# Reordered matmuls of the per-chunk output and state step (`hop_o`) in the gated delta attention, with a new PE semaphore and a changed release of `Us`

A Trainium2 kernel in raw Bass, reviewed for correctness before it was run.

## The reference

~~~python
import numpy as np
import jax
import jax.numpy as jnp
def _softmax(x, axis=-1):
    return jax.nn.softmax(x, axis=axis)
def _gelu(x):
    return jax.nn.gelu(x, approximate=True)
def _silu(x):
    return jax.nn.silu(x)
def _sigmoid(x):
    return jax.nn.sigmoid(x)
def _layernorm(x, axis=-1, eps=1e-05):
    m = jnp.mean(x, axis=axis, keepdims=True)
    v = jnp.var(x, axis=axis, keepdims=True)
    return (x - m) / jnp.sqrt(v + eps)
def _scatter_add(tgt, idx, src, axis=0):
    return tgt.at[idx].add(src)
def _segment_sum(src, seg, n):
    return jax.ops.segment_sum(src, seg, n)
kernel_name = 'mk_seq_preln_d1_jaxref_r4_95ad8f'
def setup_inputs(seed: int=0):
    np.random.seed(seed)
    _w = jnp.asarray
    def _L0_attn_setup():
        import jax, jax.numpy as jnp
        import numpy as np
        B, T, D = (4, 512, 512)
        H = 8
        DK = D // H
        DV = D // H
        KCONV = 4
        L2_EPS = 1e-06
        RMS_EPS = 1e-05
        def short_conv_silu(x, w):
            t = x.shape[1]
            xp = jnp.pad(x, ((0, 0), (KCONV - 1, 0), (0, 0)))
            y = sum((xp[:, i:i + t, :] * w[:, i] for i in range(KCONV)))
            return jax.nn.silu(y)
        def l2norm(x):
            return x * jax.lax.rsqrt(jnp.sum(x * x, axis=-1, keepdims=True) + L2_EPS)
        def delta_rule(q, k, v, beta):
            q = q * q.shape[-1] ** (-0.5)
            qt = jnp.swapaxes(q, 0, 1)
            kt = jnp.swapaxes(k, 0, 1)
            vt = jnp.swapaxes(v, 0, 1)
            bt = jnp.swapaxes(beta, 0, 1)
            def step(S, inp):
                q_, k_, v_, b_ = inp
                u = b_[..., None] * (v_ - jnp.einsum('bhk,bhkv->bhv', k_, S))
                S = S + jnp.einsum('bhk,bhv->bhkv', k_, u)
                o = jnp.einsum('bhk,bhkv->bhv', q_, S)
                return (S, o)
            S0 = jnp.zeros((q.shape[0], q.shape[2], q.shape[3], v.shape[3]), q.dtype)
            _, o = jax.lax.scan(step, S0, (qt, kt, vt, bt))
            return jnp.swapaxes(o, 0, 1)
        key = jax.random.key(seed)
        ks = jax.random.split(key, 10)
        w = 0.02
        return {'hidden_states': jax.random.normal(ks[0], (B, T, D), jnp.float32), 'Wq': jax.random.normal(ks[1], (D, D), jnp.float32) * w, 'Wk': jax.random.normal(ks[2], (D, D), jnp.float32) * w, 'Wv': jax.random.normal(ks[3], (D, D), jnp.float32) * w, 'Wb': jax.random.normal(ks[4], (D, H), jnp.float32) * w, 'conv_q': jax.random.normal(ks[5], (D, KCONV), jnp.float32) * 0.3, 'conv_k': jax.random.normal(ks[6], (D, KCONV), jnp.float32) * 0.3, 'conv_v': jax.random.normal(ks[7], (D, KCONV), jnp.float32) * 0.3, 'norm_w': jnp.ones((DV,), jnp.float32), 'Wo': jax.random.normal(ks[8], (D, D), jnp.float32) * w}
    _L0_attn_in = _L0_attn_setup()
    def _L0_ffn_setup():
        import jax, jax.numpy as jnp
        import numpy as np
        H = 512
        I = 352
        E = 16
        G = 4
        TOPK_GROUP = 2
        K = 4
        SI = 2 * I
        SCALE = 1.0
        NORM = True
        B, S = (4, 128)
        def _swiglu(h):
            g, u = jnp.split(h, 2, axis=-1)
            return jax.nn.silu(g) * u
        def _combine_weights(xt, gate_w):
            T = xt.shape[0]
            scores = jax.nn.softmax(xt @ gate_w.T, axis=-1)
            group_scores = scores.reshape(T, G, E // G).max(axis=-1)
            _, gidx = jax.lax.top_k(group_scores, TOPK_GROUP)
            gmask = jnp.zeros((T, G), bool).at[jnp.arange(T)[:, None], gidx].set(True)
            emask = jnp.repeat(gmask, E // G, axis=1)
            masked = jnp.where(emask, scores, 0.0)
            w, eidx = jax.lax.top_k(masked, K)
            if NORM:
                w = w / (w.sum(-1, keepdims=True) + 1e-20)
            w = w * SCALE
            return jnp.zeros((T, E), xt.dtype).at[jnp.arange(T)[:, None], eidx].add(w)
        key = jax.random.key(seed)
        ks = jax.random.split(key, 6)
        sc = lambda fan_in: 1.0 / np.sqrt(fan_in)
        return {'x': jax.random.normal(ks[0], (B, S, H), jnp.float32), 'gate_w': jax.random.normal(ks[1], (E, H), jnp.float32) * sc(H), 'expert_up_w': jax.random.normal(ks[2], (E, 2 * I, H), jnp.float32) * sc(H), 'expert_down_w': jax.random.normal(ks[3], (E, H, I), jnp.float32) * sc(I), 'shared_up_w': jax.random.normal(ks[4], (2 * SI, H), jnp.float32) * sc(H), 'shared_down_w': jax.random.normal(ks[5], (H, SI), jnp.float32) * sc(SI)}
    _L0_ffn_in = _L0_ffn_setup()
    _d = {'L0_attn_hidden_states': _L0_attn_in['hidden_states'], 'L0_attn_Wq': _L0_attn_in['Wq'], 'L0_attn_Wk': _L0_attn_in['Wk'], 'L0_attn_Wv': _L0_attn_in['Wv'], 'L0_attn_Wb': _L0_attn_in['Wb'], 'L0_attn_conv_q': _L0_attn_in['conv_q'], 'L0_attn_conv_k': _L0_attn_in['conv_k'], 'L0_attn_conv_v': _L0_attn_in['conv_v'], 'L0_attn_norm_w': _L0_attn_in['norm_w'], 'L0_attn_Wo': _L0_attn_in['Wo'], 'L0_ffn_gate_w': _L0_ffn_in['gate_w'], 'L0_ffn_expert_up_w': _L0_ffn_in['expert_up_w'], 'L0_ffn_expert_down_w': _L0_ffn_in['expert_down_w'], 'L0_ffn_shared_up_w': _L0_ffn_in['shared_up_w'], 'L0_ffn_shared_down_w': _L0_ffn_in['shared_down_w']}
    _x0 = _d['L0_attn_hidden_states']
    _d['L0_attn_hidden_states'] = jax.random.normal(jax.random.fold_in(jax.random.key(seed), 1), (1, 2048, 512), dtype=_x0.dtype)
    del _x0
    return _d
def reference(L0_attn_hidden_states, L0_attn_Wq, L0_attn_Wk, L0_attn_Wv, L0_attn_Wb, L0_attn_conv_q, L0_attn_conv_k, L0_attn_conv_v, L0_attn_norm_w, L0_attn_Wo, L0_ffn_gate_w, L0_ffn_expert_up_w, L0_ffn_expert_down_w, L0_ffn_shared_up_w, L0_ffn_shared_down_w):
    def _L0_attn_ref(hidden_states, Wq, Wk, Wv, Wb, conv_q, conv_k, conv_v, norm_w, Wo):
        import jax, jax.numpy as jnp
        import numpy as np
        B, T, D = (4, 512, 512)
        H = 8
        DK = D // H
        DV = D // H
        KCONV = 4
        L2_EPS = 1e-06
        RMS_EPS = 1e-05
        def short_conv_silu(x, w):
            t = x.shape[1]
            xp = jnp.pad(x, ((0, 0), (KCONV - 1, 0), (0, 0)))
            y = sum((xp[:, i:i + t, :] * w[:, i] for i in range(KCONV)))
            return jax.nn.silu(y)
        def l2norm(x):
            return x * jax.lax.rsqrt(jnp.sum(x * x, axis=-1, keepdims=True) + L2_EPS)
        def delta_rule(q, k, v, beta):
            q = q * q.shape[-1] ** (-0.5)
            qt = jnp.swapaxes(q, 0, 1)
            kt = jnp.swapaxes(k, 0, 1)
            vt = jnp.swapaxes(v, 0, 1)
            bt = jnp.swapaxes(beta, 0, 1)
            def step(S, inp):
                q_, k_, v_, b_ = inp
                u = b_[..., None] * (v_ - jnp.einsum('bhk,bhkv->bhv', k_, S))
                S = S + jnp.einsum('bhk,bhv->bhkv', k_, u)
                o = jnp.einsum('bhk,bhkv->bhv', q_, S)
                return (S, o)
            S0 = jnp.zeros((q.shape[0], q.shape[2], q.shape[3], v.shape[3]), q.dtype)
            _, o = jax.lax.scan(step, S0, (qt, kt, vt, bt))
            return jnp.swapaxes(o, 0, 1)
        x = hidden_states
        q = short_conv_silu(x @ Wq, conv_q)
        k = short_conv_silu(x @ Wk, conv_k)
        v = short_conv_silu(x @ Wv, conv_v)
        b, t = (x.shape[0], x.shape[1])
        q = q.reshape(b, t, H, DK)
        k = k.reshape(b, t, H, DK)
        v = v.reshape(b, t, H, DV)
        q = l2norm(q)
        k = l2norm(k)
        beta = jax.nn.sigmoid(x @ Wb)
        o = delta_rule(q, k, v, beta)
        o = o * jax.lax.rsqrt(jnp.mean(o * o, axis=-1, keepdims=True) + RMS_EPS) * norm_w
        o = o.reshape(b, t, H * DV)
        return o @ Wo
    def _L0_ffn_ref(x, gate_w, expert_up_w, expert_down_w, shared_up_w, shared_down_w):
        import jax, jax.numpy as jnp
        import numpy as np
        H = 512
        I = 352
        E = 16
        G = 4
        TOPK_GROUP = 2
        K = 4
        SI = 2 * I
        SCALE = 1.0
        NORM = True
        B, S = (4, 128)
        def _swiglu(h):
            g, u = jnp.split(h, 2, axis=-1)
            return jax.nn.silu(g) * u
        def _combine_weights(xt, gate_w):
            T = xt.shape[0]
            scores = jax.nn.softmax(xt @ gate_w.T, axis=-1)
            group_scores = scores.reshape(T, G, E // G).max(axis=-1)
            _, gidx = jax.lax.top_k(group_scores, TOPK_GROUP)
            gmask = jnp.zeros((T, G), bool).at[jnp.arange(T)[:, None], gidx].set(True)
            emask = jnp.repeat(gmask, E // G, axis=1)
            masked = jnp.where(emask, scores, 0.0)
            w, eidx = jax.lax.top_k(masked, K)
            if NORM:
                w = w / (w.sum(-1, keepdims=True) + 1e-20)
            w = w * SCALE
            return jnp.zeros((T, E), xt.dtype).at[jnp.arange(T)[:, None], eidx].add(w)
        Bq, Sq, _ = x.shape
        xt = x.reshape(-1, H)
        cw = _combine_weights(xt, gate_w)
        out = jnp.zeros_like(xt)
        for e in range(E):
            a = _swiglu(xt @ expert_up_w[e].T)
            out = out + cw[:, e:e + 1] * (a @ expert_down_w[e].T)
        out = out + _swiglu(xt @ shared_up_w.T) @ shared_down_w.T
        return out.reshape(Bq, Sq, H)
    x = L0_attn_hidden_states
    x = x + _L0_attn_ref(_layernorm(x, axis=-1), L0_attn_Wq, L0_attn_Wk, L0_attn_Wv, L0_attn_Wb, L0_attn_conv_q, L0_attn_conv_k, L0_attn_conv_v, L0_attn_norm_w, L0_attn_Wo)
    x = x + _L0_ffn_ref(_layernorm(x, axis=-1), L0_ffn_gate_w, L0_ffn_expert_up_w, L0_ffn_expert_down_w, L0_ffn_shared_up_w, L0_ffn_shared_down_w)
    return x
_drawn_inputs = setup_inputs
def setup_inputs(seed=0):
    import zlib
    import numpy as np
    out = dict(_drawn_inputs(seed))
    spreads = {'L0_attn_norm_w': (1.0, 0.2)}
    factors = {}
    for name, (base, spread) in spreads.items():
        noise = np.random.default_rng([zlib.crc32(name.encode()), seed]).standard_normal(out[name].shape)
        drawn = base * np.exp(spread * noise) if base else spread * noise
        out[name] = jnp.asarray(drawn.astype(out[name].dtype))
    for name, factor in factors.items():
        out[name] = (out[name] * factor).astype(out[name].dtype)
    return out
~~~

## The kernel before

This version failed with a data race:

~~~text
PsumBankConflict: PSUM bank conflict (core 0): PE WRITE(pC) and the earlier PE WRITE(pC) both use PSUM bank 7, partitions 0-31, and nothing orders them: the earlier instruction is PE instruction #452 and engine PE is only synchronized with PE instructions through #430. PSUM collision: two Tensor Engine matmuls from different row tiles (stationary operands at SBUF partitions 64 and 0, tiling mode 64x64) write the same PSUM bank quadrant (partitions 0-63 and 0-63) without ordering. The PE array runs different row tiles of one tiling mode concurrently; on trn2 this is NRT error 1004 (PSUM_COLLISION) at 4 or more fp32 columns per matmul and silently wrong sums at 1-2 columns. Order the two with a semaphore wait, or put them on different banks. (neuron-cc's scheduler fences such pairs, in a pass concourse does not run; Tile serializes the accesses to each PSUM bank.)
Prior Instruction I-3247 :  PE Matmult out=[dt.float32@pC_set+512:[[1024, 64], [1, 64]]] in=[dt.float32@S_set+16384:[[256, 64], [1, 64]], dt.float32@kq0_set+132096:[[2048, 64], [1, 64]]] start_tensor_calc=True stop_tensor_calc=False tile_size=(64, 64) tile_position=(64, 0) 
Current Instruction I-3249 :  PE Matmult out=[dt.float32@pC_set+512:[[1024, 64], [1, 64]]] in=[dt.float32@Us_set+256:[[512, 64], [1, 64]], dt.float32@PT0_set+256:[[512, 64], [1, 64]]] start_tensor_calc=False stop_tensor_calc=True tile_size=(64, 64) tile_position=(0, 0) 
~~~

Parts that the change does not touch are left out, as marked.

~~~python
from contextlib import ExitStack
import concourse.bass as bass
from concourse import mybir
F32 = mybir.dt.float32
I32 = mybir.dt.int32
ALU = mybir.AluOpType
ACT = mybir.ActivationFunctionType
AX = mybir.AxisListType
P = 128
T, D = 2048, 512
H, DH = 8, 64
NT = T // P
DC = D // P
HH = H // 2
TAPS = 4
HALO = TAPS - 1
E = 16
LN_EPS, L2_EPS, RMS_EPS = 1e-5, 1e-6, 1e-5
I = 352
IC = [P, P, I - 2 * P]
UPW = DC * 2 * I
DNW = len(IC) * D
# ... lines 23 to 28 left out
PAIRS = NT // 2
PW = 2 * P
C = 64
HB = C // 2
SLOTS = 6
FIRST, LAST = -8, NT + 3
KQ_RING, KT_RING, VH_RING, NP_RING, TT_RING, ACC_RING = 4, 7, 5, 6, 4, 6
KEEP = 10
FRONT_W = DC * D * 3 + 3 * DC * (HALO + PW) + 2 * D + 2 * DC * PW + ACC_RING * PW + DC * PW + 2 * HB * HB
SHARED_W = 2 * (UPW + DNW)
assert SHARED_W + NT * D <= FRONT_W
def least(eng, sem, n):
    if n > 0:
        eng.wait_ge(sem, n)
def attention(nc, es, x_d, wq_d, wk_d, wv_d, wb_d, cq_d, ck_d, cv_d, nw_d, wo_d, gw_d, wup_d, wdn_d, region, xall, wsh,
              s_wsh, lg, acc_d, x2n_d, xs_d):
    def sb(name, shape, dt=F32):
        return es.enter_context(nc.sbuf_tensor(name, shape, dt))
    def sem(name):
        return es.enter_context(nc.semaphore(name))
    def dram(name, shape):
        return nc.dram_tensor(name, shape, F32, kind="Internal").ap()
# ... lines 51 to 56 left out
        taken[0] += size
        if len(shape) == 2:
            return ap.rearrange("p (a b) -> p a b", b=shape[1])
        if len(shape) == 3:
            return ap.rearrange("p (a b c) -> p a b c", b=shape[1], c=shape[2])
        return ap
    w3 = carve(3, DC, D)
    raw = carve(3 * DC, HALO + PW)
    xin = [carve(D) for _ in range(2)]
    xnT = [carve(DC, PW) for _ in range(2)]
    acc = [carve(PW) for _ in range(ACC_RING)]
    vT = carve(DC, PW)
    LA = [carve(HB * HB) for _ in range(2)]
    assert taken[0] <= FRONT_W
    ident, causal = sb("ident", [P, P]), sb("causal", [P, C])
    zeros, nhalf = sb("zeros", [P, P]), sb("nhalf", [P, 16])
    wb, cw, nw = sb("wb", [P, DC, H]), sb("cw", [P, 3 * DC, TAPS]), sb("nw", [P, 1])
    wo, gw = sb("wo", [P, DC, D]), sb("gw", [P, DC, E])
    st1, mv1 = sb("st1", [P, 2, 6]), sb("mv1", [P, 2, 2])
    r1, nm1 = sb("r1", [P, 2]), sb("nm1", [P, 2])
    kq = [sb(f"kq{i}", [P, 2 * DC, PW]) for i in range(KQ_RING)]
    ktok = [sb(f"ktok{i}", [P, D]) for i in range(KT_RING)]
    sq = [sb(f"sq{i}", [P, D]) for i in range(2)]
    th, sk, rk, hb, ssq = (sb(n, [P, 2 * H]) for n in ("th", "sk", "rk", "hb", "ssq"))
    sqk = [sb(f"sqk{i}", [P, 2 * H]) for i in range(2)]
    ng = [sb(f"ng{i}", [P, 2 * H]) for i in range(4)]
    qe = [sb(f"qe{i}", [P, 2 * H]) for i in range(4)]
    vh = [sb(f"vh{i}", [P, D]) for i in range(VH_RING)]
    NP = [sb(f"NP{i}", [P, H * C]) for i in range(NP_RING)]
    TT = [sb(f"TT{i}", [P, H * C]) for i in range(TT_RING)]
    PT = [sb(f"PT{i}", [P, H * C]) for i in range(2)]
    LX, LT = sb("LX", [P, HB * HB]), sb("LT", [P, HB * HB])
    pa, pb, zc = sb("prod_a", [P, 1024]), sb("prod_b", [P, 1024]), sb("zc", [P, 256])
    Wt = sb("Wt", [P, H * HB])
    Rs, Us, S = sb("Rs", [P, D]), sb("Us", [P, D]), sb("S", [P, HH * DH])
    osb, osq = [sb(f"osb{i}", [P, D]) for i in range(2)], sb("osq", [P, D])
    so, ro = sb("so", [P, H]), sb("ro", [P, H])
    oT = sb("oT", [P, DC, P])
    x2r, x2n = [sb(f"x2r{i}", [P, D]) for i in range(2)], [sb(f"x2n{i}", [P, D]) for i in range(2)]
    st2, mv2, r2, nm2 = sb("st2", [P, 6]), sb("mv2", [P, 2]), sb("r2", [P, 1]), sb("nm2", [P, 1])
    x2g = sb("x2g", [P, DC, P])
    nd_d = dram("gram_blocks", (NT, 4 * H, HB * HB))
    vd_d, td_d = dram("inverse_turned", (DC, P, HB * HB)), dram("inverse_rows", (DC, P, HB * HB))
    def bank(name, n=1):
        return es.enter_context(nc.psum_tensor(name, [P, n, D], F32))
    pProj, pS, pT0, pT1, pG, pC = bank("pProj"), bank("pS"), bank("pT0"), bank("pT1"), bank("pG", 2), bank("pC", 2)
    s_xl, s_no, s_la, s_x2l, s_x2s, s_xns, s_xk = ([sem(f"{n}{i}") for i in range(2)] for n in (
        "x_loaded", "gram_stored", "gram_lanes", "x_again", "x2_stored", "x2n_stored", "x2n_kept"))
    s_tt = [sem(f"inverse_loaded{i}") for i in range(TT_RING)]
    s_w3 = [sem(f"proj_w_loaded{i}") for i in range(3)]
    (s_wload, s_wo, s_const, s_zero, s_init, s_S0, s_zS, s_wos, s_zeroed, s_vo, s_back) = (sem(n) for n in (
        "w_loaded", "wo_loaded", "consts", "zeros_ready", "tables_ready", "S_started", "S_psum_zero", "wo_scaled",
        "slots_zeroed", "inverse_stored", "x2n_back"))
    (s_st1, s_r1, s_xn, s_xTp, s_xnT, s_bp, s_th, s_proj, s_raw, s_halo, s_conv, s_silu, s_ktp, s_ktc, s_ksq, s_kss,
     s_qtp, s_qsq, s_qss, s_vtp, s_vh, s_coef, s_qe, s_G, s_N, s_Pp, s_PT, s_I, s_Wp, s_W, s_Xp, s_X, s_TT,
     s_Rp, s_R, s_Up, s_U, s_Op, s_O, s_Sp, s_S, s_osq, s_so, s_on, s_oTp, s_oT, s_yp, s_x2, s_st2, s_r2, s_x2n,
     s_x2Tp, s_x2g, s_lgp, s_lg, c_dve, c_pool, c_conv) = (sem(n) for n in (
         "ln1_stats", "ln1_rstd", "xn_ready", "xnT_psum", "xnT_ready", "beta_psum", "tanh_done", "proj_psum", "raw_ready",
         "halo_ready", "conv_done", "silu_done", "k_tok_psum", "k_tok_ready", "k_squared", "k_sums",
         "q_tok_psum", "q_squared", "q_sums", "v_tok_psum", "v_ready", "coefs", "q_coefs", "gram_psum", "gram_scaled",
         "P_psum", "P_ready", "inverse_done", "W_psum", "W_ready", "X_psum", "X_ready", "TT_scaled",
         "R_psum", "R_ready", "U_psum", "U_ready", "O_psum", "O_ready", "S_psum", "S_ready", "o_squared", "o_sums",
         "on_ready", "oT_psum", "oT_ready", "y_psum", "x2_ready", "ln2_stats", "ln2_rstd", "x2n_ready",
         "x2nT_psum", "x2nT_ready", "logit_psum", "logits_ready", "dve_chain", "pool_chain", "conv_chain"))
    def pair_ok(p):
        return 0 <= p < PAIRS
    def tile_ok(t):
        return 0 <= t < NT
    def capped(t):
        return max(0, min(t, NT))
    def tok(t, c=None):
        lo = P * (t % 2) + (0 if c is None else C * c)
        return slice(lo, lo + (P if c is None else C))
    def half(f):
        return slice(DH * f, DH * f + DH)
    def cols(n, w=DH):
        return slice(n * w, n * w + w)
    def by_head(ap):
        return ap.rearrange("p (h d) -> p h d", d=DH)
    def by_half(ap):
        return ap.rearrange("p (n f d) -> p f n d", f=2, d=DH)
    def half_major(ap):
        return ap.rearrange("p (f n d) -> p f n d", f=2, d=DH)
    def two_banks(ps, rows=slice(0, P)):
        return ps[rows, :, 0:HH * DH].rearrange("p f (n d) -> p f n d", d=DH)
    def heads_of(ap, t, w=DH):
        one = ap[:, H * (t % 2):H * (t % 2) + H]
        return one.rearrange("p (n f) -> p f n", f=2).unsqueeze(3).to_broadcast([P, 2, HH, w])
    def quads(ap):
        return ap.rearrange("p (c n) -> p c n", n=P)
    def block_rows(ap, b):
        return ap[HB * b:HB * b + HB, :].rearrange("p (g n) -> p g n", n=C)
    def grid(buf, off, *dims):
        whole = buf[:, :] if len(buf.shape) == 2 else buf
        return bass.AP(whole.tensor, whole.offset + off, [list(whole.ap[0])] + [list(d) for d in dims])
    with nc.Block() as block:
        @block.sync
        def _(sp):
            xv = x_d.rearrange("b (t p) d -> (b t) p d", p=P)
            av, nv = acc_d.rearrange("(t p) d -> t p d", p=P), x2n_d.rearrange("(t p) d -> t p d", p=P)
            rows = xs_d.rearrange("(q p) (c n) -> q p c n", p=P, n=P)
            zeroed = [0]
            def load_x(t):
                least(sp, s_xTp, t - 1)
                sp.dma_start(xin[t % 2][:, :], xv[t]).then_inc(s_xl[t % 2], 16)
            def store_gram(t):
                sp.wait_ge(s_N, t + 1)
                for b in range(4):
                    lane = nd_d[t][H * b:H * b + H, :].rearrange("g (i k) -> i g k", k=HB)
                    sp.dma_start(lane, block_rows(NP[t % NP_RING], b)[:, :, HB * (b % 2):HB * (b % 2) + HB])\
                        .then_inc(s_no[t % 2], 16)
            def load_lanes(t):
                b = t // 4
                sp.wait_ge(s_no[t % 2], 64 * (t // 2 + 1))
                least(sp, s_I, b - 1)
                sp.dma_start(LA[b % 2][4 * H * (t % 4):4 * H * (t % 4) + 4 * H, :], nd_d[t]).then_inc(s_la[b % 2], 16)
            def store_inverse(b):
                sp.wait_ge(s_I, b + 1)
                sp.dma_start(vd_d[b], LX[:, :]).then_inc(s_vo, 16)
                sp.dma_start(td_d[b], LT[:, :]).then_inc(s_vo, 16)
# ... lines 177 to 266 left out
        def _(pool):
            links = [0]
            def link(ins):
                ins.then_inc(c_pool, 1)
                links[0] += 1
                pool.wait_ge(c_pool, links[0])
            pool.memset(ident[:, :], 0.0).then_inc(s_const, 1)
            pool.memset(causal[:, :], 1.0).then_inc(s_const, 1)
# ... lines 275 to 280 left out
            for c in range(2):
                link(pool.affine_select(out=causal[cols(c, C), :], in_=causal[cols(c, C), :], compare_op=ALU.is_ge, fill=0.0,
                                        base=0, pattern=[[1, C]], channel_multiplier=-1))
            pool.memset(nhalf[:, :], -0.5).then_inc(s_const, 1)
# ... lines 285 to 357 left out
        def _(act):
            def make_xn(t):
                act.wait_ge(s_r1, t // 2 + 1)
                act.activation(xin[t % 2][:, :], xin[t % 2][:, :], ACT.Identity, bias=nm1[:, t % 2:t % 2 + 1],
                               scale=r1[:, t % 2:t % 2 + 1]).then_inc(s_xn, 1)
            def xnT_copy(t):
                p = t // 2
                act.wait_ge(s_xTp, t + 1)
                least(act, s_proj, 3 * DC * (p - 1))
                least(act, s_bp, p - 1)
                act.activation(xnT[p % 2][:, :, tok(t)], quads(pT0[:, 0, :]), ACT.Copy).then_inc(s_xnT, 1)
            def tanh(p):
                act.wait_ge(s_bp, p + 1)
                least(act, s_coef, 2 * p)
                act.activation(th[:, :], pT0[:, 0, 0:2 * H], ACT.Tanh, scale=0.5).then_inc(s_th, 1)
            def raw_copy(g):
                p, i = divmod(g, 3 * DC)
                at = DC * (1, 2, 0)[i // DC] + i % DC
                act.wait_ge(s_proj, g + 1)
                act.wait_ge(s_halo, 3 * p + i // DC + 1)
                least(act, s_silu, g - ACC_RING + 1)
                act.activation(raw[:, at, HALO:], pProj[:, 0, 0:PW], ACT.Copy).then_inc(s_raw, 1)
                act.activation(acc[g % ACC_RING], pProj[:, 0, 0:PW], ACT.Copy, scale=cw[:, at, TAPS - 1:TAPS])\
                   .then_inc(s_raw, 1)
            def silu(g):
                p, i = divmod(g, 3 * DC)
                act.wait_ge(s_conv, g + 1)
                if i // DC == 1:
                    least(act, s_vtp, 2 * p)
                    out = vT[:, i % DC, :]
                else:
                    least(act, s_Op, 2 * (2 * (p - KQ_RING) + 2))
                    out = kq[p % KQ_RING][:, i % DC + (DC if i >= 2 * DC else 0), :]
                act.activation(out, acc[g % ACC_RING], ACT.Silu).then_inc(s_silu, 1)
            def k_rows(t):
                act.wait_ge(s_ktp, t + 1)
                least(act, s_Sp, 2 * (t - KT_RING) + 2)
                least(act, s_qss, t - 1)
                act.activation(ktok[t % KT_RING][:, :], pT0[:, 0, :], ACT.Copy).then_inc(s_ktc, 1)
                act.activation(sq[t % 2][:, :], pT0[:, 0, :], ACT.Square).then_inc(s_ksq, 1)
            def q_squares(t):
                act.wait_ge(s_qtp, t + 1)
                act.wait_ge(s_kss, t + 1)
                act.activation(sq[t % 2][:, :], pT0[:, 0, :], ACT.Square).then_inc(s_qsq, 1)
            def w_copy(t):
                act.wait_ge(s_Wp, t + 1)
                least(act, s_Xp, t)
                for c in range(2):
                    r = slice(C * c, C * c + HB)
                    act.activation(Wt[r, :], pT1[r, 0, 0:H * HB], ACT.Copy).then_inc(s_W, 1)
            def x_copy(t):
                act.wait_ge(s_Xp, t + 1)
                for c in range(2):
                    r = slice(C * c, C * c + HB)
                    act.activation(TT[t % TT_RING][r, :].rearrange("p (g n) -> p g n", n=C)[:, :, HB:C],
                                   pT1[r, 0, 0:H * HB].rearrange("p (g n) -> p g n", n=HB), ACT.Copy).then_inc(s_X, 1)
            def u_copy(t, c):
                act.wait_ge(s_Up, 2 * t + c + 1)
                least(act, s_Sp, 2 * t + c - 1)
                r = cols(c, C)
                act.activation(Us[r, :].rearrange("p (f m) -> p f m", f=2), pC[r, :, 0:HH * DH], ACT.Copy).then_inc(s_U, 1)
            def s_copy(t, c):
                act.wait_ge(s_Sp, 2 * t + c + 1)
                act.activation(S[:, :], pS[:, 0, 0:HH * DH], ACT.Copy).then_inc(s_S, 1)
            def o_copy(t, c):
                act.wait_ge(s_Op, 2 * t + c + 1)
                least(act, s_oTp, t - 1)
                r = cols(c, C)
                act.activation(by_half(osb[t % 2][r, :]), two_banks(pC, r), ACT.Copy).then_inc(s_O, 1)
            def o_square(t):
                act.wait_ge(s_O, 2 * t + 2)
                least(act, s_so, t)
                act.activation(osq[:, :], osb[t % 2][:, :], ACT.Square).then_inc(s_osq, 1)
            def oT_copy(t):
                act.wait_ge(s_oTp, t + 1)
                least(act, s_yp, t)
                act.activation(oT[:, :, :], quads(pT1[:, 0, :]), ACT.Copy).then_inc(s_oT, 1)
            def make_x2n(t):
                act.wait_ge(s_r2, t + 1)
                least(act, s_x2Tp, t - 1)
                least(act, s_xns[t % 2], 16 * (t // 2))
                act.activation(x2n[t % 2][:, :], x2r[t % 2][:, :], ACT.Identity, bias=nm2[:, 0:1], scale=r2[:, 0:1])\
                   .then_inc(s_x2n, 1)
            def x2T_copy(t):
                act.wait_ge(s_x2Tp, t + 1)
                least(act, s_lgp, t)
                act.activation(x2g[:, :, :], quads(pT1[:, 0, :]), ACT.Copy).then_inc(s_x2g, 1)
            act.wait_ge(s_wload, 4 * 16)
            act.wait_ge(s_S0, 1)
            for u in range(FIRST, LAST):
                even = u % 2 == 0
                pk = (u + 6) // 2
                old = (u + 4) // 2
                new = (u + 7) // 2
                for s in range(SLOTS):
                    if tile_ok(u):
                        if s == 0:
                            x_copy(u)
                        if s in (1, 4):
                            u_copy(u, s // 3)
                        if s in (2, 5):
                            s_copy(u, s // 3)
                            o_copy(u, s // 3)
                    if even and pair_ok(pk):
                        if s == 0:
                            tanh(pk)
                        raw_copy(3 * DC * pk + s)
                    if not even and pair_ok((u + 5) // 2):
                        raw_copy(3 * DC * ((u + 5) // 2) + SLOTS + s)
                    if even and s == 1 and pair_ok(old):
                        silu(3 * DC * old + 10)
                        silu(3 * DC * old + 11)
                    if even and s in (3, 5) and pair_ok(pk):
                        for g in range(2):
                            silu(3 * DC * pk + s - 3 + g)
# ... lines 473 to 495 left out
        def _(pe):
            def turn(bank_, src, done):
                for c in range(DC):
                    mm = pe.transpose(bank_[:, 0, cols(c, P)], src(c), ident[:, :])
                mm.then_inc(done, 1)
            def xT(t):
# ... lines 502 to 505 left out
                else:
                    pe.wait_ge(s_xnT, t)
                turn(pT0, lambda c: xin[t % 2][:, cols(c, P)], s_xTp)
            def betas(p):
                pe.wait_ge(s_xnT, 2 * p + 2)
                if p == 0:
                    pe.wait_ge(s_wload, 4 * 16)
                for h in range(2):
                    for k in range(DC):
                        mm = pe.matmul(pT0[:, 0, H * h:H * h + H], xnT[p % 2][:, k, cols(h, P)], wb[:, k, :],
                                       start=(k == 0), stop=(k == DC - 1))
                mm.then_inc(s_bp, 1)
            def project(g):
# ... lines 519 to 525 left out
                for k in range(DC):
                    mm = pe.matmul(pProj[:, 0, 0:PW], w3[:, w, k, cols(i % DC, P)], xnT[p % 2][:, k, :],
                                   start=(k == 0), stop=(k == DC - 1))
                mm.then_inc(s_proj, 1)
            def kT(t):
# ... lines 531 to 535 left out
                else:
                    pe.wait_ge(s_ksq, t)
                turn(pT0, lambda m: kq[p % KQ_RING][:, m, tok(t)], s_ktp)
            def qT(t):
                p = t // 2
# ... lines 541 to 544 left out
                else:
                    pe.wait_ge(s_qsq, t)
                turn(pT0, lambda m: kq[p % KQ_RING][:, DC + m, tok(t)], s_qtp)
            def vT_turn(t):
                if t % 2 == 0:
                    pe.wait_ge(s_qsq, t + 2)
                else:
                    pe.wait_ge(s_vh, t)
                turn(pT0, lambda m: vT[:, m, tok(t)], s_vtp)
            def gram(t, u):
                p = t // 2
                least(pe, s_N, t)
                if t % 2 == 0:
                    least(pe, s_PT, capped(u + 2))
                for n in range(HH):
                    for c in range(2):
                        for f in range(2):
                            kk = kq[p % KQ_RING][half(f), n, tok(t, c)]
                            mm = pe.matmul(pG[cols(c, C), f, cols(n)], kk, kk, start=True, stop=True)
                mm.then_inc(s_G, 1)
            def scores(t):
                p = t // 2
                least(pe, s_N, capped(t + 5 if t % 2 else t + 4))
                for n in range(HH):
                    for c in range(2):
                        for f in range(2):
                            mm = pe.matmul(pG[cols(c, C), f, cols(n)], kq[p % KQ_RING][half(f), n, tok(t, c)],
                                           kq[p % KQ_RING][half(f), DC + n, tok(t, c)], start=True, stop=True)
                mm.then_inc(s_Pp, 1)
            def merge_w(t):
                pe.wait_ge(s_tt[t % TT_RING], 96 * (t // TT_RING + 1))
                least(pe, s_x2, t - 1)
                for g in range(H):
                    for c in range(2):
                        lo = slice(C * c + HB, C * c + C)
                        mm = pe.matmul(pT1[C * c:C * c + HB, 0, cols(g, HB)], NP[t % NP_RING][lo, g * C:g * C + HB],
                                       TT[t % TT_RING][lo, g * C + HB:g * C + C], start=True, stop=True)
                mm.then_inc(s_Wp, 1)
            def merge_x(t):
                pe.wait_ge(s_W, 2 * t + 2)
                for g in range(H):
                    for c in range(2):
                        up = slice(C * c, C * c + HB)
                        mm = pe.matmul(pT1[up, 0, cols(g, HB)], NP[t % NP_RING][up, g * C:g * C + HB],
                                       Wt[up, cols(g, HB)], start=True, stop=True)
                mm.then_inc(s_Xp, 1)
            def hop_r(t, c):
                least(pe, s_S, 2 * t + c)
                least(pe, s_O, 2 * t + c - 1)
                for n in range(HH):
                    for f in range(2):
                        mm = pe.matmul(pC[cols(c, C), f, cols(n)], kq[t // 2 % KQ_RING][half(f), n, tok(t, c)],
                                       S[half(f), cols(n)], start=True, stop=True)
                mm.then_inc(s_Rp, 1)
            def hop_u(t, c):
                pe.wait_ge(s_TT, t + 1)
                pe.wait_ge(s_R, 2 * t + c + 1)
                r = cols(c, C)
                for n in range(HH):
                    for f in range(2):
                        g = HH * f + n
                        mm = pe.matmul(pC[r, f, cols(n)], TT[t % TT_RING][r, cols(g)], Rs[r, cols(g)], start=True, stop=True)
                mm.then_inc(s_Up, 1)
            def hop_o(t, c):
                pe.wait_ge(s_PT, t + 1)
                pe.wait_ge(s_ktc, t + 1)
                pe.wait_ge(s_U, 2 * t + c + 1)
                r = cols(c, C)
                for n in range(HH):
                    for f in range(2):
                        pe.matmul(pC[r, f, cols(n)], kq[t // 2 % KQ_RING][half(f), DC + n, tok(t, c)], S[half(f), cols(n)],
                                  start=True, stop=False)
                    for f in (c, 1 - c):
                        g = HH * f + n
                        mm = pe.matmul(pC[r, f, cols(n)], PT[t % 2][r, cols(g)], Us[r, cols(g)], start=False, stop=True)
                mm.then_inc(s_Op, 1)
                for n in range(HH):
                    for f in range(2):
                        mm = pe.matmul(pS[half(f), 0, cols(n)], ktok[t % KT_RING][r, cols(2 * n + f)],
                                       Us[r, cols(HH * f + n)], start=False, stop=False, skip_group_check=True)
                mm.then_inc(s_Sp, 1)
            def oT_turn(t):
                pe.wait_ge(s_on, t + 1)
                least(pe, s_x2g, t)
                turn(pT1, lambda c: osb[t % 2][:, cols(c, P)], s_oTp)
            def out_proj(t):
                pe.wait_ge(s_oT, t + 1)
                if t == 0:
                    pe.wait_ge(s_wos, DC)
                for k in range(DC):
                    mm = pe.matmul(pT1[:, 0, :], oT[:, k, :], wo[:, k, :], start=(k == 0), stop=(k == DC - 1))
                mm.then_inc(s_yp, 1)
            def x2T(t):
                pe.wait_ge(s_x2n, t + 1)
                least(pe, s_lg, t)
                turn(pT1, lambda c: x2n[t % 2][:, cols(c, P)], s_x2Tp)
            def gate(t):
                pe.wait_ge(s_x2g, t + 1)
                least(pe, s_X, 2 * capped(t + 4))
                for k in range(DC):
                    mm = pe.matmul(pT1[:, 0, 0:E], x2g[:, k, :], gw[:, k, :], start=(k == 0), stop=(k == DC - 1))
                mm.then_inc(s_lgp, 1)
            pe.wait_ge(s_const, 5)
            pe.wait_ge(s_S0, 1)
            for i in range(2):
                mm = pe.matmul(pS[:, 0, cols(i, P)], zeros[:, :], zeros[:, :], start=(i == 0), stop=False,
                               skip_group_check=True)
            mm.then_inc(s_zS, 1)
            for u in range(FIRST, LAST):
                even = u % 2 == 0
                pk = (u + 6) // 2
                pq = (u + 5) // 2
                old = (u + 4) // 2
                new = (u + 7) // 2
                for s in range(SLOTS):
                    if tile_ok(u):
                        if s in (0, 3):
                            hop_r(u, s // 3)
                        if s in (1, 4):
                            hop_u(u, s // 3)
                        if s in (2, 5):
                            hop_o(u, s // 3)
                    if s == 0:
                        if tile_ok(u):
                            merge_x(u)
                        if even and pair_ok(pk):
                            betas(pk)
                        if not even and pair_ok(pq):
                            kT(2 * pq)
                    if s == 1:
                        if tile_ok(u + 1):
                            scores(u + 1)
                        if not even and pair_ok(pq):
                            kT(2 * pq + 1)
                        if tile_ok(u - 3):
                            gate(u - 3)
                    if s == 2:
                        if tile_ok(u - 2):
# ... lines 683 to 713 left out
        def _(dve):
            links, convs = [0], [0]
            def link(ins):
                ins.then_inc(c_dve, 1)
                links[0] += 1
            def linked():
                dve.wait_ge(c_dve, links[0])
            def ln1_stats(p):
                least(dve, s_r1, p)
# ... lines 723 to 728 left out
            def conv(g):
                dve.wait_ge(s_raw, 2 * (g + 2))
                for j in range(TAPS - 1):
                    if j:
                        dve.wait_ge(c_conv, convs[0])
                    for h in range(2):
                        i = (g + h) % (3 * DC)
# ... lines 736 to 739 left out
                        if j < TAPS - 2:
                            ins.then_inc(c_conv, 1)
                            convs[0] += 1
                        else:
                            ins.then_inc(s_conv, 1)
            def k_sums(t):
                dve.wait_ge(s_ksq, t + 1)
                least(dve, s_coef, 2 * (t // 2))
                dve.tensor_reduce(sk[:, cols(t % 2, H)], by_head(sq[t % 2][:, :]), AX.X, ALU.add).then_inc(s_kss, 1)
            def q_sums(t):
                dve.wait_ge(s_qsq, t + 1)
                least(dve, s_qe, t // 2)
                dve.tensor_reduce(ssq[:, cols(t % 2, H)], by_head(sq[t % 2][:, :]), AX.X, ALU.add).then_inc(s_qss, 1)
            def make_v(t):
                dve.wait_ge(s_vtp, t + 1)
                dve.wait_ge(s_coef, 2 * (t // 2) + 2)
                least(dve, s_R, 2 * (t - VH_RING) + 2)
                dve.tensor_tensor(by_head(vh[t % VH_RING][:, :]), by_head(pT0[:, 0, :]),
                                  sqk[t // 2 % 2][:, cols(t % 2, H)].unsqueeze(2).to_broadcast([P, H, DH]), ALU.mult)\
                   .then_inc(s_vh, 1)
            def scale_gram(t):
# ... lines 761 to 765 left out
            def mask_scores(t):
                dve.wait_ge(s_Pp, t + 1)
                least(dve, s_Op, 2 * t - 2)
                dve.tensor_tensor(half_major(PT[t % 2][:, :]), two_banks(pG),
                                  causal[:, :].unsqueeze(1).unsqueeze(1).to_broadcast([P, 2, HH, C]), ALU.mult)\
                   .then_inc(s_PT, 1)
            def residual(t, c):
                dve.wait_ge(s_vh, t + 1)
                least(dve, s_Up, 2 * t + c - 1)
                dve.wait_ge(s_Rp, 2 * t + c + 1)
                r = cols(c, C)
                dve.tensor_tensor(half_major(Rs[r, :]), two_banks(pC, r), by_half(vh[t % VH_RING][r, :]), ALU.subtract)\
                   .then_inc(s_R, 1)
            def o_sums(t):
# ... lines 780 to 791 left out
            def logits(t):
                dve.wait_ge(s_lgp, t + 1)
                dve.tensor_copy(lg[:, t, :], pT1[:, 0, 0:E]).then_inc(s_lg, 1)
            def seed(b, i):
                M = LA[b % 2]
# ... lines 797 to 825 left out
            Z_PARTS = ((0, 4, 0, 16), (4, 4, 4, 12), (8, 8, 8, 8))
            T_PARTS = ((0, 8, 8), (8, 4, 12), (12, 4, 16))
# ... lines 828 to 952 left out
G, TOPG, K = 4, 2, 4
NE = E + 2
NQ = K * T // P + E - 1
assert NQ % 2 == 1
NS = 3
def routing(nc, es, counts, scratch, lg, wsel, pos, qslot, qexp, tiles_to, s_pos, s_routed):
    def sb(name, shape, dt=F32):
        return es.enter_context(nc.sbuf_tensor(name, shape, dt))
# ... lines 961 to 980 left out
    s_z, s_e, s_d, s_k, s_sel, s_cnt = (es.enter_context(nc.semaphore(n)) for n in (
# ... lines 982 to 987 left out
    def route_pool(pool):
        pool.memset(before[:, :], 1.0).then_inc(s_k, 1)
        pool.memset(ones[:, :], 1.0).then_inc(s_k, 1)
        pool.iota(qi[:, :], pattern=[[1, NQ]], base=0, channel_multiplier=0,
                  allow_small_or_imprecise_dtypes=True).then_inc(s_k, 1)
        pool.wait_ge(s_k, 3)
        pool.affine_select(out=before[:, :], in_=before[:, :], compare_op=ALU.is_gt, fill=0.0,
                           base=0, pattern=[[1, P]], channel_multiplier=-1).then_inc(s_k, 1)
    def route_pe(pe):
        pe.wait_ge(s_k, 4)
        pe.wait_ge(s_sel, 1)
        flat = sel[:, :, :].rearrange("p t e -> p (t e)")
        pe.matmul(pre[:, :], before[:, :], flat, start=True, stop=True).then_inc(s_cnt, 1)
        pe.matmul(tot[:, :], ones[:, :], flat, start=True, stop=True).then_inc(s_cnt, 1)
    def route_dve(dve, between):
        n, links = [0], [0]
# ... lines 1004 to 1081 left out
def experts(nc, es, wup_d, wdn_d, xs_d, ys_d, acc_d, xall, lg, wsel, pos, qslot, qexp, tiles_to, wsh, s_wsh, out):
    N = 512
    NG = T // N
    TPG = N // P
    UNITS = 2 * len(IC)
    def sb(name, shape, dt=F32):
        return es.enter_context(nc.sbuf_tensor(name, shape, dt))
    def sem(name):
        return es.enter_context(nc.semaphore(name))
# ... lines 1091 to 1095 left out
    NB = len(gath)
# ... lines 1097 to 1104 left out
    def bank(n):
        return es.enter_context(nc.psum_tensor(n, [P, N], F32))
    pG, pU = [bank(f"pG{i}") for i in range(2)], [bank(f"pU{i}") for i in range(2)]
    pD = [bank(f"pD{i}") for i in range(TPG)]
    pX, pA, pYq = pD[0], pD[1], pD[2]
    s_w, s_accl, s_id = sem("weights_loaded"), sem("acc_loaded"), sem("ident_ready")
    s_xgp, s_xg = sem("group_turned_psum"), sem("group_turned")
    s_scat = sem("rows_scattered")
    s_xl, s_ys = [sem(f"slots_loaded{i}") for i in range(2)], [sem(f"slots_stored{i}") for i in range(2)]
    s_xTp, s_xT, s_gp, s_g, s_up, s_a, s_aTp, s_aT, s_yp, s_y = (sem(n) for n in (
        "slotsT_psum", "slotsT_ready", "gate_psum", "gate_silu", "up_psum", "gated_ready", "gatedT_psum",
        "gatedT_ready", "y_psum2", "y_ready"))
    s_sup, s_ssg, s_sa, s_sdn, s_sacc = (sem(n) for n in (
        "shared_up_psum", "shared_silu", "shared_gated", "shared_down_psum", "shared_added"))
    s_gath = [sem(f"rows_gathered{i}") for i in range(NB)]
    s_comb, s_cch, s_out = sem("combined"), sem("combine_chain"), sem("out_stored")
    COMBINE_AT = {"up": 1, "down": 1}
    SD = 3
    EVENTS = UNITS + TPG
    FRONT_AT = (16, 22, 28, 34, 40, 46, 50, 54, 58, 62, 66, 72, 78, 84, 90, 96)
    front, tail = range(0, NG - 1), range(NG - 1, NG)
    FRONT = (("turn", 0), ("turn", 1), ("up", 0), ("counts", 0), ("down", 0), ("up", 1), ("turn", 2), ("down", 1),
             ("up", 2), ("down", 2))
    TAIL = (("turn", 3), ("up", 3), ("down", 3))
    assert NG == 4
    DNF = TPG * len(front)
# ... lines 1131 to 1152 left out
    def wait_pos(eng, s, value):
        if not (isinstance(value, int) and value <= 0):
            eng.wait_ge(s, value)
    s_pos, s_routed = sem("pos_ready"), sem("routed")
    route_act, route_pool, route_pe, route_dve = routing(nc, es, pD[0], w[:, 2], lg, wsel, pos, qslot, qexp, tiles_to,
                                                         s_pos, s_routed)
    with nc.Block() as block:
# ... lines 1160 to 1184 left out
        def _(pool):
# ... lines 1186 to 1196 left out
            for s in range(1, E):
# ... lines 1198 to 1204 left out
                pool.wait_ge(s_yp, done)
                pool.nop(nofuse=True)
                pool.wait_ge(s_id, 2)
                load_expert(pool, w[:, s % NS], wup_d[s], wdn_d[s], s_w)
# ... lines 1209 to 1427 left out
def program(nc, x, wq, wk, wv, wb, cq, ck, cv, nw, wo, gw, wup, wdn, out):
    with ExitStack() as es:
        lg = es.enter_context(nc.sbuf_tensor("lg", [P, NT, E], F32))
        wsel = es.enter_context(nc.sbuf_tensor("wsel", [P, NT, K], F32))
        pos = es.enter_context(nc.sbuf_tensor("pos", [P, NT, K], I32))
        qslot = es.enter_context(nc.sbuf_tensor("qslot", [1, NQ], I32))
        qexp = es.enter_context(nc.sbuf_tensor("qexp", [1, NQ], I32))
        tiles_to = es.enter_context(nc.sbuf_tensor("tiles_to", [1, E], I32))
        xs_d = nc.dram_tensor("slot_rows", (NQ * P, D), F32, kind="Internal").ap()
        region = es.enter_context(nc.sbuf_tensor("front_region", [P, FRONT_W], F32))
        wsh = [region[:, (UPW + DNW) * i:(UPW + DNW) * (i + 1)] for i in range(2)]
        xall = region[:, SHARED_W:SHARED_W + NT * D].rearrange("p (t d) -> p t d", d=D)
        s_wsh = es.enter_context(nc.semaphore("shared_w_loaded"))
        x2n_d = nc.dram_tensor("x2_normed", (T, D), F32, kind="Internal").ap()
        acc_d = nc.dram_tensor("partial_sums", (T, D), F32, kind="Internal").ap()
        ys_d = nc.dram_tensor("slot_results", (NQ * P, D), F32, kind="Internal").ap()
# ... lines 1444 to 1448 left out
_INS = ['L0_attn_hidden_states', 'L0_attn_Wq', 'L0_attn_Wk', 'L0_attn_Wv', 'L0_attn_Wb', 'L0_attn_conv_q',
        'L0_attn_conv_k', 'L0_attn_conv_v', 'L0_attn_norm_w', 'L0_attn_Wo']
def kernel(**inputs):
    import numpy as np
    import concourse.bacc as bacc
    from concourse.bass_utils import run_bass_kernel_spmd
    nc = bacc.Bacc("TRN2", target_bir_lowering=False, num_devices=1)
    laid = {n: np.asarray(inputs[n]) for n in _INS}
    laid['gate_T'] = np.asarray(inputs['L0_ffn_gate_w']).T
# ... lines 1458 to 1463 left out
    for n, a in laid.items():
        a = np.ascontiguousarray(a)
        arrays[f"in_{n}"] = a
        args.append(nc.dram_tensor(f"in_{n}", a.shape, mybir.dt.from_np(a.dtype), kind="ExternalInput").ap())
    args.append(nc.dram_tensor("out_0", (1, T, D), F32, kind="ExternalOutput").ap())
# ... lines 1469 to 1472 left out
~~~

## The change

The output step adds two products into `pC`: query times old state, whose row tile follows the head half `f`, and masked scores times `Us`, whose row tile follows the chunk `c`. The new order issues all the query-state products first, one bank per row tile, then the state update in `pS`, then the score products. A semaphore `s_QS` on the last query-state product orders the score products whose row tile differs from that of the bank's earlier writes. Since the score products now come last, `Us` is released by `s_Op` instead of `s_Sp`.

~~~diff
--- before.py
+++ after.py
@@ -109,16 +109,16 @@
         "slots_zeroed", "inverse_stored", "x2n_back"))
     (s_st1, s_r1, s_xn, s_xTp, s_xnT, s_bp, s_th, s_proj, s_raw, s_halo, s_conv, s_silu, s_ktp, s_ktc, s_ksq, s_kss,
      s_qtp, s_qsq, s_qss, s_vtp, s_vh, s_coef, s_qe, s_G, s_N, s_Pp, s_PT, s_I, s_Wp, s_W, s_Xp, s_X, s_TT,
      s_Rp, s_R, s_Up, s_U, s_Op, s_O, s_Sp, s_S, s_osq, s_so, s_on, s_oTp, s_oT, s_yp, s_x2, s_st2, s_r2, s_x2n,
-     s_x2Tp, s_x2g, s_lgp, s_lg, c_dve, c_pool, c_conv) = (sem(n) for n in (
+     s_x2Tp, s_x2g, s_lgp, s_lg, s_QS, c_dve, c_pool, c_conv) = (sem(n) for n in (
          "ln1_stats", "ln1_rstd", "xn_ready", "xnT_psum", "xnT_ready", "beta_psum", "tanh_done", "proj_psum", "raw_ready",
          "halo_ready", "conv_done", "silu_done", "k_tok_psum", "k_tok_ready", "k_squared", "k_sums",
          "q_tok_psum", "q_squared", "q_sums", "v_tok_psum", "v_ready", "coefs", "q_coefs", "gram_psum", "gram_scaled",
          "P_psum", "P_ready", "inverse_done", "W_psum", "W_ready", "X_psum", "X_ready", "TT_scaled",
          "R_psum", "R_ready", "U_psum", "U_ready", "O_psum", "O_ready", "S_psum", "S_ready", "o_squared", "o_sums",
          "on_ready", "oT_psum", "oT_ready", "y_psum", "x2_ready", "ln2_stats", "ln2_rstd", "x2n_ready",
-         "x2nT_psum", "x2nT_ready", "logit_psum", "logits_ready", "dve_chain", "pool_chain", "conv_chain"))
+         "x2nT_psum", "x2nT_ready", "logit_psum", "logits_ready", "QS_psum", "dve_chain", "pool_chain", "conv_chain"))
     def pair_ok(p):
         return 0 <= p < PAIRS
     def tile_ok(t):
         return 0 <= t < NT
@@ -412,9 +412,9 @@
                     act.activation(TT[t % TT_RING][r, :].rearrange("p (g n) -> p g n", n=C)[:, :, HB:C],
                                    pT1[r, 0, 0:H * HB].rearrange("p (g n) -> p g n", n=HB), ACT.Copy).then_inc(s_X, 1)
             def u_copy(t, c):
                 act.wait_ge(s_Up, 2 * t + c + 1)
-                least(act, s_Sp, 2 * t + c - 1)
+                least(act, s_Op, 2 * t + c - 1)
                 r = cols(c, C)
                 act.activation(Us[r, :].rearrange("p (f m) -> p f m", f=2), pC[r, :, 0:HH * DH], ACT.Copy).then_inc(s_U, 1)
             def s_copy(t, c):
                 act.wait_ge(s_Sp, 2 * t + c + 1)
@@ -611,19 +611,24 @@
                 pe.wait_ge(s_U, 2 * t + c + 1)
                 r = cols(c, C)
                 for n in range(HH):
                     for f in range(2):
-                        pe.matmul(pC[r, f, cols(n)], kq[t // 2 % KQ_RING][half(f), DC + n, tok(t, c)], S[half(f), cols(n)],
-                                  start=True, stop=False)
-                    for f in (c, 1 - c):
-                        g = HH * f + n
-                        mm = pe.matmul(pC[r, f, cols(n)], PT[t % 2][r, cols(g)], Us[r, cols(g)], start=False, stop=True)
-                mm.then_inc(s_Op, 1)
+                        mm = pe.matmul(pC[r, f, cols(n)], kq[t // 2 % KQ_RING][half(f), DC + n, tok(t, c)],
+                                       S[half(f), cols(n)], start=(n == 0), stop=False, skip_group_check=True)
+                mm.then_inc(s_QS, 1)
                 for n in range(HH):
                     for f in range(2):
                         mm = pe.matmul(pS[half(f), 0, cols(n)], ktok[t % KT_RING][r, cols(2 * n + f)],
                                        Us[r, cols(HH * f + n)], start=False, stop=False, skip_group_check=True)
                 mm.then_inc(s_Sp, 1)
+                for f in (c, 1 - c):
+                    if f != c:
+                        pe.wait_ge(s_QS, 2 * t + c + 1)
+                    for n in range(HH):
+                        g = HH * f + n
+                        mm = pe.matmul(pC[r, f, cols(n)], PT[t % 2][r, cols(g)], Us[r, cols(g)], start=False, stop=True,
+                                       skip_group_check=True)
+                mm.then_inc(s_Op, 1)
             def oT_turn(t):
                 pe.wait_ge(s_on, t + 1)
                 least(pe, s_x2g, t)
                 turn(pT1, lambda c: osb[t % 2][:, cols(c, P)], s_oTp)
~~~

## The check

The check is the build for the chip, then a run in the instruction-level simulator with its race detector on. The run must end, and the outputs must be finite and agree with the reference within bounds. The ways it can end:

A. it passes
B. a data race: two accesses to the same memory (SBUF, PSUM or DRAM) that nothing orders, a PSUM bank conflict among them
C. a semaphore race: a wait that different increments can meet, or an increment or clear that is not ordered with a wait and can change what the wait sees
D. deadlock or hang: instructions wait on each other for ever, whether the build finds the cycle, the simulator stops, or the run times out
E. NaN or inf turns up in an output or on the way
F. wrong values: finite, but they differ from the reference by more than the check allows
G. a read of memory that was never written or still holds another tile's data, or an access out of bounds
H. the build refuses the kernel: no space, an operand or instruction that the hardware rules do not allow, or a check of the builder such as low-precision accumulation
I. the chip stops the program with an error

## The review, before the run

**PSUM row tiles in `pC` (the old failure).** The query-state matmuls read `S[half(f), ...]`, so bank `f` is written only from row tile 64f. The score matmuls read rows `r = cols(c, C)`, so they run on row tile 64c.
- For `f == c` both products share a row tile, and no wait is needed. In the old run the same-tile pair in bank 6 went unreported, and the report named bank 7.
- For `f == 1 - c` the row tiles differ, and `pe.wait_ge(s_QS, 2 * t + c + 1)` comes first. `mm.then_inc(s_QS, 1)` sits on n=3, f=1, the last matmul of that loop, so it also covers bank 0, whose last write is one instruction earlier.
- `s_QS` rises once per `hop_o`. Chunk (t, c) brings it to 2t+c+1, from 1 to 32 over 16 tiles, and each wait matches one increment.

**Other writers of `pC`, same quadrants.**
- `hop_r` to `hop_u` is ordered by `s_R`, which DVE raises after `s_Rp`.
- `hop_u` to the query-state loop is ordered by `s_U`, which ACT raises after `s_Up`.
- `hop_o(t-1, c)` to `hop_r(t, c)` is ordered by `least(pe, s_O, 2 * t + c - 1)`, which is the count after `o_copy(t-1, c)`.
- The two chunks use partitions 0-63 and 64-127, so they share no quadrant.

**Written bits.** `start=(n == 0)` clears the whole bank on the quadrants of `r`, once per bank. Columns n=1..3 then find clear bits and overwrite what `hop_u` left. The PSUM page of the Trainium skill describes this as a valid idiom for groups on disjoint columns. Only `pS` is written before the score products, so all 256 columns still have their bits set and accumulate. `skip_group_check=True` is on both loops, as `pS` already does.

**`pS`.** Successive updates alternate row tiles. `hop_r` waits for `s_S` at 2t+c, which follows the earlier `s_Sp`, so they are ordered. `s_copy` also reads `pS` before the next update.

**`S`.** `s_copy` overwrites `S` after `s_Sp`. The query-state reads precede the state update on PE, so moving the score products behind `s_Sp` exposes no read of `S`.

**`Us`.** The last reader is now the score loop. `u_copy(t, c)` waits for `s_Op >= 2t+c-1`, exactly the completion of `hop_o(t-1, c)`. The state-update reads come earlier in the same PE stream and are covered.

**Other releases.** `ktok` waits on `s_Sp` and is read only by the state update. `PT[t % 2]` waits on `s_Op >= 2t-2`, which is tile t-2 finished. The `kq` ring waits on `s_Op`, now signalled after every use.

**Deadlock.** The `s_QS` wait depends only on earlier PE work. `s_copy` precedes `o_copy` on ACT, and `s_Sp` precedes `s_Op` on PE. `u_copy` waits only on the previous tile's `s_Op`.

**Semaphore list.** `s_QS` and `"QS_psum"` stand in the same position, with 59 names on each side. About 91 semaphores in attention leave room under the 256 on the core, of which some are reserved.

**Other small tiles.** `gram` and `scores` keep bank `f` on row tile `f`. `merge_w` to `merge_x` is ordered by `s_W`. In the visible order, `merge_x(t)` to a later `merge_w` should be covered by `hop_u`'s wait on `s_TT`, which should follow `x_copy`; the scaling code is not shown.

**Numerics.** Both terms and their operands are unchanged. Only the issue order differs, in fp32.

**Least trust.** Two things remain. A left-out wait on `s_Sp` might have stood for "score products done", though every visible reader of `Us` and `PT` is accounted for. Also, the old run stopped in the first `hop_o`, so the later traffic through shared `pT1` was not exercised by it.

Chances: A 80%, B 9%, C 1%, D 2%, E 2%, F 4%, G 1%, H 1%, I 0%.

Forecast: A

## The result

The version failed with a data race.

~~~text
PsumBankConflict: PSUM bank conflict (core 0): PE WRITE(pT1) and the earlier DVE READ(pT1) both use PSUM bank 3, partitions 0-31, and nothing orders them: the earlier instruction is DVE instruction #660 and engine PE is only synchronized with DVE instructions through #659. Two engines may not access one 2048-byte PSUM bank within the same 32-partition quadrant at the same time, reads included and whether or not their bytes overlap (here partitions 0-127 on DVE and 0-127 on PE): the bank is one single-ported RAM per partition and the hardware does not arbitrate. On trn2 the NEFF runs to completion and NRT reports TRAINIUM_NC_ERROR_TYPE_PSUM_COLLISION (NRT_EXEC_COMPLETED_WITH_ERR, code 1004), a colliding read can return corrupted data and a colliding Activation or DVE write is mostly dropped; measured for every pairing of a PE write, an Activation read or write and a DVE read or write in one block, clean across quadrants and across banks. Order the two with a semaphore wait, or put them on different banks. (neuron-cc's scheduler fences such pairs, in a pass concourse does not run; Tile serializes the accesses to each PSUM bank.)
Prior Instruction I-7981 : DVE TensorTensor wait:S[y_psum]>=15 out=[dt.float32@x2r0_set:[[512, 128], [1, 512]]] in=[dt.float32@x2r0_set:[[512, 128], [1, 512]], dt.float32@pT1_set:[[512, 128], [1, 512]]] op=AluOpType.add  update:S[x2_ready]++1
Current Instruction I-6604 :  PE Matmult wait:S[X_ready]>=32 out=[dt.float32@pT1_set:[[512, 128], [1, 16]]] in=[dt.float32@gw_set:[[64, 128], [1, 16]], dt.float32@x2g_set:[[512, 128], [1, 128]]] start_tensor_calc=True stop_tensor_calc=False tile_size=(128, 128) tile_position=(0, 0) 
~~~

## The repair

A later version passed the same check. Against the failing version:

~~~diff
--- before.py
+++ after.py
@@ -640,18 +640,19 @@
                     mm = pe.matmul(pT1[:, 0, :], oT[:, k, :], wo[:, k, :], start=(k == 0), stop=(k == DC - 1))
                 mm.then_inc(s_yp, 1)
             def x2T(t):
                 pe.wait_ge(s_x2n, t + 1)
                 least(pe, s_lg, t)
                 turn(pT1, lambda c: x2n[t % 2][:, cols(c, P)], s_x2Tp)
             def gate(t):
                 pe.wait_ge(s_x2g, t + 1)
                 least(pe, s_X, 2 * capped(t + 4))
+                least(pe, s_x2, capped(t + 2))
                 for k in range(DC):
                     mm = pe.matmul(pT1[:, 0, 0:E], x2g[:, k, :], gw[:, k, :], start=(k == 0), stop=(k == DC - 1))
                 mm.then_inc(s_lgp, 1)
             pe.wait_ge(s_const, 5)
             pe.wait_ge(s_S0, 1)
             for i in range(2):
                 mm = pe.matmul(pS[:, 0, cols(i, P)], zeros[:, :], zeros[:, :], start=(i == 0), stop=False,
                                skip_group_check=True)
             mm.then_inc(s_zS, 1)
@@ -1120,19 +1121,19 @@
         "slotsT_psum", "slotsT_ready", "gate_psum", "gate_silu", "up_psum", "gated_ready", "gatedT_psum",
         "gatedT_ready", "y_psum2", "y_ready"))
     s_sup, s_ssg, s_sa, s_sdn, s_sacc = (sem(n) for n in (
         "shared_up_psum", "shared_silu", "shared_gated", "shared_down_psum", "shared_added"))
     s_gath = [sem(f"rows_gathered{i}") for i in range(NB)]
     s_comb, s_cch, s_out = sem("combined"), sem("combine_chain"), sem("out_stored")
     COMBINE_AT = {"up": 1, "down": 1}
     SD = 3
     EVENTS = UNITS + TPG
-    FRONT_AT = (16, 22, 28, 34, 40, 46, 50, 54, 58, 62, 66, 72, 78, 84, 90, 96)
+    FRONT_AT = (16, 22, 28, 34, 40, 46, 62, 67, 72, 77, 82, 86, 91, 95, 99, 103)
     front, tail = range(0, NG - 1), range(NG - 1, NG)
     FRONT = (("turn", 0), ("turn", 1), ("up", 0), ("counts", 0), ("down", 0), ("up", 1), ("turn", 2), ("down", 1),
              ("up", 2), ("down", 2))
     TAIL = (("turn", 3), ("up", 3), ("down", 3))
     assert NG == 4
     DNF = TPG * len(front)
     def wup(part, k):
         return wsh[part][:, 2 * I * k:2 * I * (k + 1)]
     def wdn(part, c):
~~~

## Which parts matter

Each of these was run through the same check:

- only the part of the repair at lines 649 to 649 (from `for k in range(DC):`) of the failing version: deadlocked ("DeadlockException: Deadlock detected! / simulate(): machine quiescent with 14 timeline(s) still parked — deadlock: /   core 0 I-8048: parked on SemWait { wait: SyncWait { sync_type: semaphore, id: 197, ant_name: Some("rows_scattered"), wait_mode: sem_ge_imm, wait_value: Some(1024), wait_reg: None }, receive_overhead_ns: 0 }")
- only the part of the repair at lines 1129 to 1129 (from `FRONT_AT = (16, 22, 28, 34, 40, 46, 50, 54, 58, 62, 66, 72, 78, 84, 90`) of the failing version: failed with a data race, as before

## Why

**The two accesses.** Both are in `pT1`. The earlier one is a DVE add that waits `S[y_psum]>=15` and reads 512 columns. `out_proj` raises `s_yp` once per tile, so this is the add after `out_proj(14)`; it raises `s_x2` to 15. The later one is the first matmul of `gate`, writing 16 columns of the same bank after `S[X_ready]>=32`.

**Which gate.** `least(pe, s_X, 2 * capped(t + 4))` gives 32 for t = 12 to 15.
- t = 12 is excluded. `oT_turn(14)` waits `least(pe, s_x2g, t)`, so for x2T(13). That waits `least(pe, s_lg, t)`, so for the logits of gate(12). Hence gate(12) comes before `out_proj(14)`.
- t = 14 and 15 are excluded. They wait for `s_x2g` of a tile whose x2n is built from its x2, so from the add of tile 14 or a later one.
- That leaves gate(13), which `if tile_ok(u - 3)` issues at u = 16, slot 1.

**Why nothing orders them.** gate(13) waits for `s_x2g >= 14`, which `oT_turn(14)` had already awaited, and for `s_X >= 32`, which gate(12) had already awaited. Neither follows the add of tile 14.

In earlier rounds the order came by a detour. gate(t) is issued in round t+3, after `merge_x(t + 3)`. That needs the W copy, so `merge_w(t + 3)`, which waits `least(pe, s_x2, t - 1)`. For tile t+3 this means s_x2 >= t+2, so the add of tile t+1 is done. The last such case is t = 12, with merge_w(15). For t = 13 it would take merge_w(16), and NT is 16. In the drain rounds the detour is gone and the capped `s_X` wait adds nothing.

**Relation to the change.** The diff touches `hop_o`, `u_copy` and the semaphore list, not `gate` or any access to `pT1`. The earlier run stopped at a `pC` conflict in PE order before this point, so it could not show this one. No `pC` conflict was reported this time, although hop_o(15, 1), at u = 15, stands before gate(13) in PE order.

**The repair.** `least(pe, s_x2, capped(t + 2))` puts into `gate` the condition that merge_w(t+3) used to supply. For t = 13 it asks for 15, the increment of the very add in the message. For t = 14 it asks for 16, which closes the same gap if the left-out schedule repeats per round. For t up to 12 it is implied already. This is a real order between the DVE read and the PE write, so it cures the race and does not merely silence the check.

The runs of parts agree. With the gate wait alone the race was not reported and the run went on to a deadlock. With `FRONT_AT` alone the race remained. The gate wait, not the `FRONT_AT` change, is therefore what removes this race.

**The second fault.** With the gate wait alone, one instruction stayed parked on `rows_scattered` for 1024, and 14 timelines were parked in all. Changing `FRONT_AT` as well removed this. The name belongs to `s_scat` in `experts`. The instructions that wait on it and raise it are left out, so waiter and holder cannot be placed in code order. Whether that hang was latent or is brought out by the added wait is not settled, since the race ended the other runs.

## On a chip

It can do harm on a chip. The Trainium skill's PSUM page says that a TensorE write and a VectorE read in one bank and quadrant at once raise `PSUM_COLLISION` (status 1004) and that colliding reads mostly return wrong data. By the message, gate(13) also writes 16 of the 512 columns that the add reads; whether the two overlap in time on a given run is not shown.

## The review in hindsight

The review judged the `pC` work rightly: no run above reports that conflict again. It missed a fault outside the diff.

The gap shows beside "**Other small tiles.**": no run contradicts what it says, but `pT1` is followed there only through `merge_w` and `merge_x`. The other PE writers of that bank, `oT_turn`, `out_proj`, `x2T` and `gate`, got no line. The closing remark that "the later traffic through shared `pT1` was not exercised by it" names the right bank, yet no count was made and B stayed at 9%.

The DVE add is left out, but enough is visible. `out_proj` fills `pT1` and raises `s_yp`; `merge_w` waits on `s_x2` before reusing the bank, which marks `s_x2` as the reader's release. `gate` waits only on `s_x2g` and `s_X`, so its safety rests on merge_w(t+3). Putting t = 13 into `capped(t + 4)` gives the same 16 as t = 12, while tile 16 has no `merge_w`. The slot of `out_proj` is left out, but merge_w(t+3) waits for the add of tile t+1, so out_proj(t+1) stands before gate(t) up to t = 12. If that order goes on for t = 13, the gap shows before any run.

## What to carry to other kernels

When a run has stopped at a first race, everything behind it in program order is untested, so a fix of that race needs a walk through every other shared bank to the end of the pipeline. For each writer of a shared PSUM bank, find the wait on the last reader before it; if the order comes only through another stage's wait, check the drain rounds in which that stage no longer runs. A wait value capped at the tile count adds no further order once an earlier instruction on the same engine has already waited for it.
